# A change to a kernel

A Trainium2 kernel in raw Bass. Each change is traced through the code before it is run; then its result is given, and at the end why.

## The inputs

From the reference program:

~~~python
kernel_name = 'mk_xattn_seq_d4_seqx_r4_14c2b4'
~~~

The reference program's inputs, by name, type and shape:

~~~text
x: float32 [8, 256, 512]
ctx_2048: float32 [8, 256, 512]
mask_BxS2_ik0: int32 [8, 256]
L0_xattn_ln1_w: float32 [512]
L0_xattn_ln1_b: float32 [512]
L0_xattn_ln2_w: float32 [512]
L0_xattn_ln2_b: float32 [512]
L0_xattn_maa_x: float32 [512]
L0_xattn_maa_w1: float32 [512, 160]
L0_xattn_maa_w2: float32 [5, 32, 512]
L0_xattn_maa_stack: float32 [1, 5, 512]
L0_xattn_time_decay: float32 [512]
L0_xattn_td_w1: float32 [512, 64]
L0_xattn_td_w2: float32 [64, 512]
L0_xattn_u: float32 [32, 16, 1]
L0_xattn_Wr: float32 [512, 512]
L0_xattn_Wk: float32 [512, 512]
L0_xattn_Wv: float32 [512, 512]
L0_xattn_Wg: float32 [512, 512]
L0_xattn_Wo: float32 [512, 512]
L0_xattn_gn_w: float32 [512]
L0_xattn_gn_b: float32 [512]
L0_xattn_ffn_maa_k: float32 [512]
L0_xattn_ffn_maa_r: float32 [512]
L0_xattn_Wfk: float32 [512, 512]
L0_xattn_Wfr: float32 [512, 512]
L0_xattn_Wfv: float32 [512, 512]
L1_xattn_q_w: float32 [512, 512]
L1_xattn_q_b: float32 [512]
L1_xattn_kv_w: float32 [512, 1024]
L1_xattn_kv_b: float32 [1024]
L1_xattn_out_w: float32 [512, 512]
L1_xattn_out_b: float32 [512]
L1_xattn_postnorm_w: float32 [512]
L1_xattn_mlp_w1: float32 [512, 2048]
L1_xattn_mlp_b1: float32 [2048]
L1_xattn_mlp_w2: float32 [2048, 512]
L1_xattn_mlp_b2: float32 [512]
L2_xattn_ln1_w: float32 [512]
L2_xattn_ln1_b: float32 [512]
L2_xattn_ln2_w: float32 [512]
L2_xattn_ln2_b: float32 [512]
L2_xattn_maa_x: float32 [512]
L2_xattn_maa_w1: float32 [512, 160]
L2_xattn_maa_w2: float32 [5, 32, 512]
L2_xattn_maa_stack: float32 [5, 512]
L2_xattn_time_decay: float32 [512]
L2_xattn_decay_w1: float32 [512, 64]
L2_xattn_decay_w2: float32 [64, 512]
L2_xattn_faaaa: float32 [32, 16]
L2_xattn_Wr: float32 [512, 512]
L2_xattn_Wk: float32 [512, 512]
L2_xattn_Wv: float32 [512, 512]
L2_xattn_Wg: float32 [512, 512]
L2_xattn_Wo: float32 [512, 512]
L2_xattn_gn_w: float32 [512]
L2_xattn_gn_b: float32 [512]
L2_xattn_ffn_maa_k: float32 [512]
L2_xattn_ffn_maa_r: float32 [512]
L2_xattn_ffn_Wk: float32 [512, 512]
L2_xattn_ffn_Wr: float32 [512, 512]
L2_xattn_ffn_Wv: float32 [512, 512]
L3_xattn_w_q: float32 [512, 512]
L3_xattn_w_k: float32 [512, 512]
L3_xattn_w_v: float32 [512, 512]
L3_xattn_w_o: float32 [512, 512]
L3_xattn_alpha: float32 []
~~~

## The kernel

This version passes the check below. Parts that the changes do not touch are left out, as marked.

~~~python
import numpy as np
from contextlib import ExitStack
from dataclasses import dataclass
import concourse.bass as bass
from concourse import mybir
F32 = mybir.dt.float32
F32R = mybir.dt.float32r
I32 = mybir.dt.int32
ALU = mybir.AluOpType
ACT = mybir.ActivationFunctionType
AX = mybir.AxisListType.X
P = 128
E = 512
NC = E // P
B = 8
T = 256
TT = T // P
S = 16
HT = P // S
DM = 32
DD = 64
NG = 16
EPS = 1e-5
(LN1W, LN1B, MAAX, DECAY, BONUS, GNW, GNB, LN2W, LN2B, FMK, FMR) = range(11)
NPAR = 11
JOBS = (A_XK, G_PG, D_XT, A_PK, C_OT, D_FR, A_XV, D_FK, A_XW, A_PV, C_GNT, D_FV, A_XR, A_PD1, C_WO, A_PD2, A_PR,
        A_XG, F_XT, A_CF, F_W1) = range(21)
NJ = len(JOBS)
(E_XT, E_FR, E_FK, E_FV) = EARLY = tuple(range(21, 25))
KIND = {E_XT: D_XT, E_FR: D_FR, E_FK: D_FK, E_FV: D_FV}
LAST_JOBS = (G_PG, D_XT, C_OT, D_FR, C_GNT, C_WO, D_FK, D_FV, E_XT, E_FK, E_FR)
END_JOBS = (C_OT, D_FV, C_GNT, C_WO, E_XT, E_FK, E_FR, E_FV)
BUFFER = {A_XK: 0, G_PG: 1, D_XT: 0, A_PK: 1, C_OT: 0, D_FR: 1, A_XV: 0, D_FK: 1, A_XW: 0, A_PV: 1, C_GNT: 0, D_FV: 1,
          A_XR: 0, A_PD1: 1, C_WO: 0, A_PD2: 1, A_PR: 0, A_XG: 1, F_XT: 0, A_CF: 1, F_W1: 0}
LAST_BUFFER = {G_PG: 1, D_XT: 0, C_OT: 1, D_FR: 0, C_GNT: 1, C_WO: 1, D_FK: 0, D_FV: 1, E_XT: 0, E_FK: 1, E_FR: 0}
END_BUFFER = {D_FV: 1, C_OT: 0, C_GNT: 0, C_WO: 0, E_XT: 1, E_FK: 0, E_FR: 1, E_FV: 0}
BEHIND = {**{j: 2 for j in (D_XT, D_FR, D_FK, D_FV)}, **{j: 1 for j in (C_OT, C_GNT, C_WO)}, G_PG: 0,
          **{j: -1 for j in (A_XK, A_PK, A_XV, A_XW, A_PV, A_XR, A_PD1, A_PD2, A_PR, A_XG, A_CF)},
          **{j: -2 for j in (F_XT, F_W1)}, **{j: 1 for j in EARLY}}
EVACUATED = {A_XK: ("shift_mixed", 5, 1), G_PG: ("g", 1, 1), D_XT: ("mix2", 10, 10), A_PK: ("k", 1, 1),
             C_OT: ("gn_scaled", 1, 1), D_FR: ("gate2", 1, 1), A_XV: ("shift_mixed", 5, 2), D_FK: ("relu", 1, 1),
             A_XW: ("shift_mixed", 5, 3), A_PV: ("v", 1, 1), C_GNT: ("gated", 1, 1), D_FV: ("x_new", 1, 1),
             A_XR: ("shift_mixed", 5, 4), A_PD1: ("tanh_d", 4, 4), C_WO: ("x_mid", 1, 1), A_PD2: ("ew", 1, 1),
             A_PR: ("ruk", 1, 1), A_XG: ("shift_mixed", 5, 5), F_XT: ("mix0", 4, 4), A_CF: ("uv", 1, 1),
             F_W1: ("tanh1", 8, 8), E_XT: ("mix2", 10, 10), E_FR: ("gate2", 1, 1), E_FK: ("relu", 1, 1),
             E_FV: ("x_new", 1, 1)}
TURN = {A_XK: 0, A_XV: 1, A_XW: 2, A_XR: 3, A_XG: 4}
FIELD = {A_XK: 0, A_XV: 2, A_XW: 1, A_XR: 3, A_XG: 4}
FIELDS = (0, 2, 1, 3)
(V_LN2, V_NORM2, V_LN1, V_ROOT, V_SCALE, V_READ_O, GUEST) = range(100, 107)
PE_SLOTS = [[A_XK, G_PG], [D_XT, A_PK, C_OT], [], [D_FR], [A_XV], [D_FK], [A_XW], [A_PV, C_GNT], [],
            [D_FV, A_XR, A_PD1, C_WO], [], [A_PD2], [A_PR, A_XG], [F_XT, A_CF], [], [F_W1]]
ACT_SLOTS = [[], [G_PG, D_XT], [A_PK, C_OT], [D_FR], [], [D_FK], [], [A_PV, C_GNT], [], [], [A_PD1], [A_PD2],
             [A_PR, V_NORM2], [V_LN1], [F_XT], [F_W1]]
DVE_SLOTS = [[A_XK], [G_PG, D_XT], [], [V_ROOT, C_OT], [A_XV], [], [A_XW], [], [C_GNT], [D_FV, A_XR],
             [V_LN1, C_WO, V_LN2], [], [], [A_PR, A_XG], [F_XT], [A_CF]]
POOL_SLOTS = [[A_XK], [], [], [], [A_XV], [], [A_XW], [], [], [], [A_XR, V_LN2], [V_LN1], [], [A_XG], [], []]
PE_LAST = [[G_PG], [D_XT], [C_OT], [], [D_FR], [C_GNT], [C_WO, D_FK], [], [], [D_FV], [E_XT], [], [E_FK], [E_FR],
           [], []]
ACT_LAST = [[], [G_PG, D_XT], [C_OT], [], [D_FR], [C_GNT], [], [], [D_FK, V_NORM2], [], [], [E_XT], [], [E_FK],
            [E_FR], []]
DVE_LAST = [[], [G_PG], [D_XT], [V_ROOT, C_OT], [], [], [C_GNT], [], [C_WO], [V_LN2], [D_FV], [], [E_XT], [], [], []]
POOL_LAST = [[], [], [], [], [], [], [], [], [V_LN2], [], [], [], [], [], [], []]
PE_END = ([C_OT, D_FV, C_GNT, GUEST, C_WO, GUEST, GUEST, E_XT, GUEST, GUEST, E_FK, E_FR, E_FV, GUEST, GUEST, GUEST],
          [C_OT, D_FV, C_GNT, GUEST, C_WO, GUEST, E_XT, GUEST, GUEST, E_FK, E_FR, E_FV])
ACT_END = ([C_OT, C_GNT, GUEST, GUEST, V_NORM2, GUEST, E_XT, GUEST, GUEST, E_FK, E_FR, GUEST, GUEST, GUEST],
           [C_OT, C_GNT, GUEST, GUEST, V_NORM2, E_XT, GUEST, GUEST, E_FK, E_FR])
DVE_END = [V_ROOT, C_OT, D_FV, C_GNT, C_WO, V_LN2, E_XT, E_FV]
POOL_END = [V_LN2]
R_ON_POOL = (2, 4, 8, 9, 13, 14)
LAG = 2
# ... lines 72 to 84 stand in the diff
ROOT_STEPS = 2 + 3 * NEWTON
def up_to(n, per, k):
    return n * per + k
def wait(eng, sem, value):
    if not (isinstance(value, int) and value <= 0):
        eng.wait_ge(sem, value)
def wait_apart(eng, s, sem, value):
    if not (isinstance(value, int) and value <= 0):
        eng.wait_ge(sem, value)
        eng.nop().then_inc(s["parted"], 1)
def in_step(t, j):
    if j in EARLY:
        return t == B or t == B - 1 and j != E_FV
    if j in KIND.values() and j != D_FV:
        return 2 <= t < B
    return 0 <= t - BEHIND[j] < B and not (j == D_FV and t > B)
def order(t):
    return {B - 1: LAST_JOBS, B: END_JOBS}.get(t, JOBS)
def buffer(t, j):
    return {B - 1: LAST_BUFFER, B: END_BUFFER}.get(t, BUFFER).get(j)
def slots(st, g, table, last, end):
    if st.first_t == B:
        return end if g == LAG else []
    return (last if st.first_t == B - 1 else table)[g]
@dataclass
class Piece:
    t: int
    slot: int
    product: int
    made: int
    out: int = 0
    streamed: bool = False
    kind: int = 0
    batch: int = 0
    q: int = 0
    gw: int = 0
    home: str = ""
    load: int = 0
    weights: int = 0
    next_weights: tuple = ()
    next_batch: int = -1
def context_sem(home):
    return "guest_ctx" if home == "gc" else "guest_ctx" + home[-1]
def all_pieces():
    layers, made, out, gw, loads, weights = [], 0, 0, 0, dict(gc=0, e0=0, e1=0, xin0=0, xin1=0), 0
    for layer in range(2):
# ... lines 131 to 137 stand in the diff
                if product > 0:
                    listed.append(Piece(t, g, sum(p.product >= 0 for p in listed), made))
                else:
                    per = 4 if streamed else 2
                    u, batch = unit + i // per, (unit + i // per) // 2
                    home = CONTEXT_IN[layer].get(batch, "gc")
                    sem = context_sem(home)
# ... lines 145 to 155 stand in the diff
            here = [n for n in after if n.home == p.home]
            stream = [n for n in after if n.streamed]
            if here and here[0].batch != p.batch:
                p.next_batch = here[0].batch
            if p.streamed and stream:
                p.next_weights = (stream[0].kind, stream[0].q)
        layers.append(listed)
    return layers
PIECES = all_pieces()
class Step:
    def __init__(self, layer, t, u=None):
        self.first_t, self.layer = t, layer
        self.t = tt = t if u is None else u * 2 + t
        self.parity = t % 2
        self.u = 0 if u is None else u
        self.wkv = 0 <= t < B
        self.mid, self.end = 0 <= t - 1 < B, 0 <= t - 2 < B
        self.ahead, self.first = 0 <= t + 1 < B, 0 <= t + 2 < B
        made = sum(in_step(i, j) for i in range(-2, t) for j in (*JOBS, *EARLY)) + layer * B * NJ
        self.jobs = made if u is None else u * (2 * NJ) + made
    def n(self, behind):
        return self.t + (B * self.layer - behind)
    def pieces(self, slot=None):
        return [p for p in PIECES[self.layer] if p.t == self.first_t and slot in (None, p.slot)]
    def at(self, value, per):
        return value if isinstance(self.u, int) else self.u * per + value
    def job(self, j):
        jobs = order(self.first_t)
        return self.jobs + sum(in_step(self.first_t, i) for i in jobs[:jobs.index(j) + 1])
    def last_user(self, j):
        at = buffer(self.first_t, j)
        for back in range(3):
            jobs = order(self.first_t - back)
            for i in reversed(jobs[:jobs.index(j)] if back == 0 else jobs):
                if buffer(self.first_t - back, i) == at and in_step(self.first_t - back, i):
                    return i, back
        return None, 0
def pipeline(eng, layer, body):
    for t in (-2, -1, 0, 1):
        body(Step(layer, t))
    with eng.Fori(0, 2) as u:
        body(Step(layer, 2, u))
        body(Step(layer, 3, u))
    for t in (6, 7, 8):
        body(Step(layer, t))
def rwkv_layer(nc, layer, k, sems, w, x_src, x_dst, v_rows, guest=None, products=None):
    ident, stT, s0, red, centre, same = (k[n] for n in ("ident", "stT", "s0", "red", "centre", "same"))
    tag = f"r{layer}_"
    with ExitStack() as ctx:
        def sb(name, shape, dt=F32):
            return ctx.enter_context(nc.sbuf_tensor(tag + name, shape, dt))
        wr, wk, wv, wg, wo = (sb(n, [P, NC, E]) for n in ("wr", "wk", "wv", "wg", "wo"))
        wfk, wfr, wfv = (sb(n, [P, NC, E]) for n in ("wfk", "wfr", "wfv"))
        w1 = sb("w1", [P, NC, 5 * DM])
        td1 = sb("td1", [P, NC, DD])
        w2 = sb("w2", [P, 6, E // 2])
        par = sb("par", [P, NPAR, NC])
        derived = sb("derived", [P, 4, NC])
        corner = sb("corner", [P, 2, B, NC])
        decay = [sb(f"decay{i}", [P, NC, T + 1]) for i in range(2)]
        kT = [sb(f"kT{i}", [P, NC, T]) for i in range(2)]
        rT = [sb(f"rT{i}", [P, NC, T]) for i in range(2)]
        gT = [sb(f"gT{i}", [P, NC, T]) for i in range(2)]
        uv = [sb(f"uv{i}", [P, NC, T]) for i in range(2)]
        xr = [sb(f"xr{i}", [P, TT, E]) for i in range(2)]
        oP = sb("oP", [P, NC, T])
        ring = [sb(f"ring{i}", [P, 4, T]) for i in range(RING)]
        xin = [sb(f"xin{i}", [P, 1024]) for i in range(2)]
        sx, m0, m1, vb = (sb(n, [P, 1024]) for n in ("sx", "m0", "m1", "vb"))
        ext = sb("ext", [P, NC, T + 1])
        c0, c1, e0, e1 = (sb(n, [P, 1024]) for n in ("c0", "c1", "e0", "e1"))
        th = sb("th", [P, 6, T])
        sameu = sb("sameu", [P, NC, P])
        of_decay, of_gate = slice(0, DD), slice(DD, DD + DM)
        small = sb("small", [P, 336])
        gc, gw, gs = sb("gc", [P, NC, T]), sb("gw", [P, NC, P]), sb("gs", [P, T])
        norms = {w: (small[:, o:o + 12].rearrange("p (a b) -> p a b", a=2),
                     small[:, o + 16:o + 20].rearrange("p (a b) -> p a b", a=2),
                     small[:, o + 24:o + 26], small[:, o + 28:o + 30], small[:, o + 20:o + 22])
                 for w, o in (("1", 0), ("2", 32))}
        hvar = small[:, 64:128]
        hve = small[:, 128:192]
        hrs = small[:, 192:256]
        nhalf = k["nhalf"]
        def cm(x):
            return x[:, :].rearrange("p (c t) -> p c t", c=NC)
        def tm(x):
            return x[:, :].rearrange("p (s e) -> p s e", s=TT)
        D = k["D"]
        dcm = [d[:, :, :].rearrange("p b (c t) -> p (b c) t", t=T) for d in D]
        O, r_now = k["O"][0][:, 0:T], k["O"][1][:, 0:T]
        wrep, guest_bank = k["V"]
        pieces_here = PIECES[layer]
        if products:
            held = [(wo, wfr), (wfk, wfv)]
            product_out = [x[:, :].rearrange("p (o n) -> p o n", n=E) for x in (c0, c1, e0, e1)]
        context = dict(e0=cm(e0), e1=cm(e1), xin0=cm(xin[0]), xin1=cm(xin[1]), gc=gc[:, :, :])
        first_streamed = [p for p in pieces_here if p.streamed][0]
        def guest_weights(p):
            return ((wfk, wfv) if p.t < 2 else (wk, wv))[p.kind]
        def guest_stage(p):
            if p.streamed:
                return gs[:, :]
            return xr[1][:, p.out % 2, :] if p.t < 2 else m1[:, p.out % 2 * E:p.out % 2 * E + E]
        s = sems
        xs = x_src.rearrange("b (s p) e -> b p s e", p=P)
        xd = x_dst.rearrange("b (s p) e -> b p s e", p=P)
        def target(st, j):
            at = buffer(st.first_t, j)
            return D[at], dcm[at]
        def mixed_in(st, turn, behind=-1):
            return (m0, m1)[(turn + st.parity + behind + 1) % 2]
        with nc.Block() as block:
            @block.sync
            def _(sp):
                def load(sem, *pairs):
                    for dst, name in pairs:
                        sp.dma_start(dst[:, :, :], w[name].rearrange("(c p) n -> p c n", p=P)).then_inc(s[sem], 16)
                def load_x(st):
                    if st.wkv:
                        wait_apart(sp, s, s["tanh_d"], up_to(st.n(0), 4, 4))
                    wait_apart(sp, s, s["x_loaded"], up_to(st.n(-2), 16, 0))
                    sp.dma_start(tm(xin[st.parity]), xs[st.t + 2]).then_inc(s["x_loaded"], 16)
                def load_ahead():
                    sp.dma_start(w2[:, :, :], w["w2"]).then_inc(s["weights_a"], 16)
                    load("weights_a", (wk, "Wk"), (wv, "Wv"), (td1, "td1"), (wr, "Wr"), (wg, "Wg"))
                def load_wo_wfr():
                    load("weights_c", (wo, "Wo"), (wfr, "Wfr"))
                def load_wfk_wfv():
                    load("weights_d", (wfk, "Wfk"), (wfv, "Wfv"))
                def load_context(home, batch):
                    sp.dma_start(context[home], guest["ctxT"][batch]).then_inc(s[context_sem(home)], 16)
                def load_behind():
                    if products:
                        for pair, dsts in zip(products["weights"], held):
                            for dram, dst in zip(pair, dsts):
                                sp.dma_start(dst[:, :, :], dram.rearrange("(c p) n -> p c n", p=P)).then_inc(s["prod_w"], 16)
                    else:
                        load_wo_wfr()
                        load_guest_weights(wfk, wfv)
                    for home in ("e0", "e1", "gc"):
                        first = [p.batch for p in pieces_here if p.home == home]
                        if first:
                            load_context(home, first[0])
                    load_piece(first_streamed.kind, first_streamed.q)
                def load_guest_weights(*dsts):
                    for dst, name in zip(dsts, ("keys_w", "values_w")):
                        sp.dma_start(dst[:, :, :], guest[name]).then_inc(s["guest_w"], 16)
                def load_piece(kind, q):
                    sp.dma_start(gw[:, :, :], guest[("keys_w", "values_w")[kind]][:, :, q * P:(q + 1) * P])\
                        .then_inc(s["guest_gw"], 16)
                def store_product(p):
                    i = p.product
                    if i % 2 == 1:
                        wait_apart(sp, s, s["guest_read"], p.made + 1)
                        sp.dma_start(products["out"][i // 4][:, 2 * (i // 2 % 2):2 * (i // 2 % 2) + 2, :],
                                     product_out[i // 2]).then_inc(s["prod_stored"], 16)
# ... lines 313 to 319 stand in the diff
                    batch, q, sem = st.at(p.batch, 1), p.q, s[f"guest_out{p.out % 2}"]
                    wait_apart(sp, s, s["guest_made"], st.at(p.made + 1, 8))
                    if p.next_weights:
                        load_piece(*p.next_weights)
                    if p.next_batch >= 0:
                        load_context(p.home, st.at(p.next_batch, 1))
                    wait_apart(sp, s, s["guest_read"], st.at(p.made + 1, 8))
                    stage = guest_stage(p)
                    if not p.streamed and p.kind == 0:
                        sp.dma_start(guest["keys"][batch][:, 2 * q:2 * q + 2, :], stage.rearrange("p (o t) -> p o t", t=T))\
                            .then_inc(sem, 16)
                    elif not p.streamed:
                        sp.dma_start(guest["values"][batch][:, q, :], stage).then_inc(sem, 16)
                    elif p.kind == 0:
                        sp.dma_start(guest["keys"][batch][:, q, :], stage).then_inc(sem, 16)
# ... lines 335 to 341 stand in the diff
                    wait_apart(sp, s, s["v"], up_to(st.n(-1), 1, 1))
                    for c in range(NC):
                        for q in range(4):
                            rows = v_rows[1 - st.parity][c * P + q:c * P + q + 1, :]
                            to = bass.AP(rows.tensor, rows.offset + 1, [[4 * T, 4], [S * T, HT], [1, T - 1]])
                            sp.dma_start(to, cm(vb)[32 * q:32 * q + 32, c, 0:T - 1]).then_inc(s["v_stored"], 16)
                    wait_apart(sp, s, s["v_stored"], up_to(st.n(-1), 16 * 16, 16 * 16))
                def load_v(parity, g):
                    c, jg = g // 4, g % 4
                    rows = v_rows[parity][c * P + 4 * jg:c * P + 4 * jg + 1, :]
                    spread = bass.AP(rows.tensor, rows.offset, [[S * T, HT], [0, S], [1, 4 * T]])
                    sp.dma_start(ring[g % RING][:, :, :].rearrange("p j t -> p (j t)"), spread)\
                        .then_inc(s[f"v_ring{g % RING}"], 16)
                def body(st):
                    if st.first_t == -2:
                        sp.dma_start(par[:, :, :], w["par"]).then_inc(s["weights"], 16)
                        load("weights", (w1, "w1"))
                    if st.first:
                        load_x(st)
                    if st.first_t == -2:
# ... lines 362 to 370 stand in the diff
                        wait_apart(sp, s, s["k"], up_to(n, 1, 1))
                        wait_apart(sp, s, s["v"], up_to(n, 1, 1))
                        wait_apart(sp, s, s["tanh_d"], up_to(n, 4, 4))
                        load_guest_weights(wk, wv)
                        for home in ("xin0", "xin1"):
                            load_context(home, [p.batch for p in pieces_here if p.home == home][0])
                    if st.first_t == 0:
                        for p in pieces_here:
                            if p.t < 0:
                                store_piece(st, p)
                    if st.mid:
                        wait_apart(sp, s, s["x_stored"], up_to(st.n(1), 16, -16))
                        sp.dma_start(tm_(xr[1 - st.parity]), xs[st.t - 1]).then_inc(s["x_residual"], 16)
                    for g in range(NG):
                        if g == NG - RING and st.ahead:
                            store_v(st)
                        if st.wkv:
                            wait_apart(sp, s, s["reduced"], up_to(st.n(0), NG, g + 1))
                        if st.wkv and g + RING < NG:
                            load_v(st.parity, g + RING)
                        if st.ahead and g + RING >= NG:
                            load_v(1 - st.parity, g + RING - NG)
                        if st.end and g == STORE_AT:
                            wait_apart(sp, s, s["x_new"], up_to(st.n(2), 1, 1))
                            sp.dma_start(xd[st.t - 2], tm_(xr[st.parity])).then_inc(s["x_stored"], 16)
                        if st.wkv:
                            for p in st.pieces(g + 1):
                                store_piece(st, p)
                    late = PE_END[layer][PE_END[layer].index(E_FV):].count(GUEST)
                    if st.first_t == B:
                        for p in st.pieces()[:len(st.pieces()) - late]:
                            store_piece(st, p)
                    if st.first_t == B:
                        wait_apart(sp, s, s["x_new"], up_to(st.n(1), 1, 1))
                        sp.dma_start(xd[st.t - 1], tm_(xr[1 - st.parity])).then_inc(s["x_stored"], 16)
                        for p in st.pieces()[len(st.pieces()) - late:]:
                            store_piece(st, p)
                def tm_(x):
                    return x[:, :, :]
                pipeline(sp, layer, body)
                sp.wait_ge(s["x_stored"], up_to(layer, 16 * B, 16 * B))
                for i in range(2):
                    sp.wait_ge(s[f"guest_out{i}"], 16 * (pieces_here[-1].out + 1) // 2)
                if products:
                    sp.wait_ge(s["prod_stored"], 16 * 4)
            @block.tensor
            def _(pe):
                pe.wait_ge(s["zeros"], up_to(layer, 5, 5))
                def free(st, j):
                    i, back = st.last_user(j)
                    if i is not None:
                        sem, per, k_ = EVACUATED[i]
                        pe.wait_ge(s[sem], up_to(st.n(BEHIND[i] + back), per, k_))
                    return target(st, j)
                def transposes_cm(dst, src):
                    for c in range(NC):
                        for tt in range(TT):
                            m = pe.transpose(dst[:, c, tt * P:(tt + 1) * P], src[:, tt, c * P:(c + 1) * P], ident[:, :])
                    return m
                def product_cm(dst, wt, x):
                    for o in range(NC):
                        for c in range(NC):
                            m = pe.matmul(dst[:, o, :], wt[:, c, o * P:(o + 1) * P], x[:, c, :],
                                          start=(c == 0), stop=(c == NC - 1))
                    return m
                def product_tm(dst, wt, x):
                    for tt in range(TT):
                        for c in range(NC):
                            m = pe.matmul(dst[:, tt, :], x[:, c, tt * P:(tt + 1) * P], wt[:, c, :],
                                          start=(c == 0), stop=(c == NC - 1))
                    return m
                def from_both_halves(dst, f):
                    for i in range(2):
                        for half in range(2):
                            rows = slice(DD * half, DD * half + DD)
                            m = pe.matmul(dst[:, 2 * half + i, :], w2[rows, f, i * P:(i + 1) * P], th[rows, f, :],
                                          start=True, stop=True)
                    return m
                def dense(st, j):
                    dt_, dc = free(st, j)
# ... lines 451 to 455 left out
                    elif j == D_FR:
                        pe.wait_ge(s["mix2"], up_to(n, 10, 10 if early else 5))
                        m = product_tm(dt_, wfr, cm(e0))
                    elif j == D_FK:
                        if st.first_t == 2:
                            pe.wait_ge(s["weights_d"], up_to(layer, 16 * 2, 16 * 2))
                        pe.wait_ge(s["mix2"], up_to(n, 10, 5 if early else 10))
                        m = product_cm(dc, wfk, cm(e1))
                    elif j == D_FV:
                        pe.wait_ge(s["kk"], up_to(n, 1, 1))
                        m = product_tm(dt_, wfv, cm(e1))
# ... lines 467 to 475 left out
                    elif j == C_WO:
                        if st.first_t == 1:
# ... lines 478 to 517 left out
                def product(p):
                    i = p.product
# ... lines 520 to 528 left out
                def guest_piece(st, p):
                    if p.product >= 0:
                        return product(p)
                    q, x = p.q, context[p.home]
                    wait(pe, s["guest_read"], st.at(p.made, 8))
                    if p.streamed:
                        pe.wait_ge(s["guest_gw"], st.at(16 * (p.gw + 1), 16 * 8))
                    elif q == 0:
                        pe.wait_ge(s["guest_w"], 16 * 2 * p.weights)
                    if q == 0:
                        pe.wait_ge(s[context_sem(p.home)], st.at(16 * p.load, 16))
                    if not p.streamed and p.kind == 0:
                        for o in range(2):
                            m = keys_tile(guest_bank[:, o * T:(o + 1) * T], guest_weights(p), x, 2 * q + o)
                    elif not p.streamed:
                        for c in range(NC):
                            m = pe.matmul(guest_bank[:, :], x[:, c, q * P:(q + 1) * P], guest_weights(p)[:, c, :],
                                          start=(c == 0), stop=(c == NC - 1))
                    elif p.kind == 0:
                        m = keys_tile(guest_bank[:, 0:T], gw, x, 0)
                    else:
                        for tt in range(TT):
                            at = slice(tt * P, (tt + 1) * P)
                            for c in range(NC):
                                m = pe.matmul(guest_bank[:, at], x[:, c, at], gw[:, c, :],
                                              start=(c == 0), stop=(c == NC - 1))
                    m.then_inc(s["guest_made"], 1)
                def reduce_heads(st, g, behind):
                    c, jg = g // 4, g % 4
                    n = st.n(behind)
                    if jg == 0:
                        wait(pe, s["o_read"], up_to(n, NC, c))
                    on_pool = sum(i <= g for i in R_ON_POOL)
                    if g in R_ON_POOL:
                        pe.wait_ge(s["rs_pool"], up_to(n, len(R_ON_POOL), on_pool))
                    else:
                        pe.wait_ge(s["rs"], up_to(n, NG - len(R_ON_POOL), g + 1 - on_pool))
                    for q in range(4):
                        m = pe.matmul(O[32 * q:32 * q + 32, :], red[:, jg, :], ring[g % RING][:, q, :],
                                      start=(jg == 0), stop=(jg == 3))
                    m.then_inc(s["reduced"], 1)
                def body(st):
                    if st.first_t == -2:
                        pe.wait_ge(s["weights"], up_to(layer, 16 * 2, 16 * 2))
                        pe.wait_ge(s["ready"], up_to(layer, 14, 14))
                    if st.first_t == -1:
                        pe.wait_ge(s["weights_a"], up_to(layer, 16 * 6, 16 * 6))
                    ended = iter(st.pieces())
                    for g in range(NG):
                        if g >= LAG and st.wkv:
                            reduce_heads(st, g - LAG, 0)
                        if g < LAG and st.mid:
                            reduce_heads(st, g - LAG + NG, 1)
                        for j in slots(st, g, PE_SLOTS, PE_LAST, PE_END[layer]):
                            if j == GUEST:
                                guest_piece(st, next(ended))
                            elif in_step(st.first_t, j):
                                dense(st, j)
                        if st.first_t < B:
                            for p in st.pieces(g):
                                guest_piece(st, p)
                pipeline(pe, layer, body)
            @block.scalar
            def _(act):
                act.wait_ge(s["weights"], up_to(layer, 16 * 2, 16 * 2))
                act.wait_ge(s["zeros"], up_to(layer, 5, 5))
                act.wait_ge(s["ready"], up_to(layer, 14, 14))
                def normalise(st, n, which, x, out):
                    _, _, _, rstd, shift = norms[which]
                    act.wait_ge(s["rstd" + which], up_to(n, 4, 4))
                    for tt in range(TT):
                        act.activation(out[:, tt, :], x[:, tt, :], ACT.Identity, bias=shift[:, tt:tt + 1],
                                       scale=rstd[:, tt:tt + 1]).then_inc(s["normed" + which], 1)
                def dense(st, j):
                    if j in (V_LN1, V_NORM2):
                        if j == V_LN1 and st.first:
                            normalise(st, st.n(-2), "1", tm(xin[st.parity]), tm(xin[st.parity]))
                        if j == V_NORM2 and st.mid:
                            normalise(st, st.n(1), "2", xr[1 - st.parity], tm(c1))
                        return
                    if not in_step(st.first_t, j):
                        return
                    dt_, dc = target(st, j)
                    q, n = st.parity, st.n(BEHIND[j])
                    act.wait_ge(s["dense"], st.job(j))
# ... lines 614 to 621 stand in the diff
                                                   bias=par[:, LN2B, c:c + 1], scale=derived[:, 2 * i, c:c + 1])
                            m.then_inc(s["tmp2"], 1)
                    elif j == D_FR:
                        act.activation(tm(e0), dt_[:, :, :], ACT.Tanh, scale=0.5).then_inc(s["gate2"], 1)
                    elif j == D_FK:
                        act.activation(cm(e1), dc, ACT.Relu).then_inc(s["relu"], 1)
                        act.wait_ge(s["relu"], up_to(n, 1, 1))
                        act.activation(e1[:, :], e1[:, :], ACT.Square).then_inc(s["kk"], 1)
# ... lines 630 to 636 stand in the diff
                            m = act.activation(dc[:, c, :], dc[:, c, :], ACT.Identity,
                                               bias=par[:, GNB, c:c + 1], scale=par[:, GNW, c:c + 1])
                        m.then_inc(s["gn_affine"], 1)
                    elif j == F_XT:
                        for c in range(NC):
                            m = act.activation(dc[:, c, :], dc[:, c, :], ACT.Identity,
                                               bias=par[:, LN1B, c:c + 1], scale=par[:, LN1W, c:c + 1])
                        m.then_inc(s["affine1"], 1)
                        wait(act, s["mixed"], up_to(st.n(-1), 5, 5) if st.ahead else 0)
                        act.activation(ext[:, :, 0:1], stT[:, bass.ds(st.t + 2, 1), 1, :].rearrange("p a c -> p c a"),
                                       ACT.Copy).then_inc(s["ext"], 1)
                        act.wait_ge(s["affine1"], up_to(n, 1, 1))
                        act.activation(ext[:, :, 1:T + 1], dc, ACT.Copy).then_inc(s["ext"], 1)
                    elif j == F_W1:
                        for f in FIELDS:
                            for half in range(2):
                                act.activation(th[DD * half:DD * half + DM, f, :], dt_[f * DM:(f + 1) * DM, 0, 0:T],
                                               ACT.Tanh).then_inc(s["tanh1"], 1)
                    elif j == A_PK:
                        wait(act, s["kv"], up_to(n, NG, -NG))
                        act.activation(kT[1 - q][:, :, :], dc, ACT.Copy).then_inc(s["k"], 1)
                    elif j == A_PR:
                        wait(act, s["rs_pool"], up_to(n, len(R_ON_POOL), -len(R_ON_POOL)))
                        act.activation(rT[1 - q][:, :, :], dc, ACT.Copy).then_inc(s["r"], 1)
                    elif j == A_PD1:
                        for half in range(2):
                            act.activation(th[DD * half:DD * half + DD, 5, :], dt_[of_decay, 0, 0:T],
                                           ACT.Tanh).then_inc(s["tanh_d"], 1)
                        for half in range(2):
                            act.activation(th[DD * half:DD * half + DM, 4, :], dt_[of_gate, 0, 0:T],
                                           ACT.Tanh).then_inc(s["tanh_d"], 1)
                    elif j == A_PD2:
                        new = decay[1 - q][:, :, 1:T + 1]
                        for c in range(NC):
                            m = act.activation(new[:, c, :], dc[:, c, :], ACT.Exp, bias=par[:, DECAY, c:c + 1])
                        m.then_inc(s["ew"], 1)
                        act.wait_ge(s["ew"], up_to(n, 1, 1))
                        act.activation(new, new, ACT.Exp, scale=-1.0).then_inc(s["decay"], 1)
                    elif j == A_PV:
                        wait(act, s["uv"], up_to(n, 1, 0))
                        wait(act, s["v_stored"], up_to(n, 16 * 16, 0))
                        act.activation(cm(vb), dc, ACT.Copy).then_inc(s["v"], 1)
                    elif j == G_PG:
                        wait(act, s["gated"], up_to(n, 1, -1))
                        act.activation(gT[q][:, :, :], dc, ACT.Tanh, scale=0.5).then_inc(s["g_tanh"], 1)
                def read_piece(st, p):
                    act.wait_ge(s["guest_made"], st.at(p.made + 1, 8))
                    if p.product >= 0:
                        act.activation(product_out[p.product // 2][:, p.product % 2, :], guest_bank[:, :], ACT.Copy)\
                           .then_inc(s["guest_read"], 1)
                        return
                    stage = guest_stage(p)
                    if p.streamed:
                        wait(act, s[f"guest_out{(p.out + 1) % 2}"], st.at(16 * ((p.out + 1) // 2), 16 * 4))
                    else:
                        wait(act, s[f"guest_out{p.out % 2}"], 16 * (p.out // 2))
                    if p.kind == 0 and guest["bias"]:
                        tiles = 1 if p.streamed else 2
                        for o in range(tiles):
                            at, col = slice(o * T, o * T + T), tiles * p.q + o
                            m = act.activation(stage[:, at], guest_bank[:, at], ACT.Identity,
                                               bias=k["keys_bias"][:, col:col + 1])
                        m.then_inc(s["guest_read"], 1)
                    else:
                        m = act.activation(stage, guest_bank[:, 0:T] if p.streamed else guest_bank[:, :], ACT.Copy)
                        m.then_inc(s["guest_read"], 1)
                def next_decay(batch_parity, n, c):
                    if c == 0:
                        act.wait_ge(s["decay"], up_to(n, 1, 1))
                    wait(act, s["scanned"], up_to(n, 2 * NG, 8 * c))
                    act.activation(wrep[:, :].rearrange("p (j t) -> p j t", t=T),
                                   decay[batch_parity][:, c:c + 1, 0:T].broadcast_to([P, 2, T]),
                                   ACT.Copy).then_inc(s["wrep"], 1)
                def next_r(st, c):
                    n = st.n(0)
                    if c == 0:
                        act.wait_ge(s["r"], up_to(n, 1, 1))
                    wait(act, s["rs"], up_to(n, NG - len(R_ON_POOL), sum(i < 4 * c and i not in R_ON_POOL for i in range(NG))))
                    act.activation(r_now, rT[st.parity][:, c, :], ACT.Copy).then_inc(s["r_now"], 1)
                def body(st):
                    ended = iter(st.pieces())
                    for g in range(NG):
                        if st.first_t == -1 and g == FIRST_DECAY_AT:
                            next_decay(1 - st.parity, st.n(-1), 0)
                        if st.wkv and g % 4 == 0:
                            if g > 0 or st.first_t > 0:
                                next_decay(st.parity, st.n(0), g // 4)
                            next_r(st, g // 4)
                        if st.first_t < B:
                            for p in st.pieces(g - 1):
# ... lines 727 to 793 left out
            def _(dve):
                dve.wait_ge(s["weights"], up_to(layer, 16 * 2, 16 * 2))
# ... lines 796 to 829 left out
                def dense(st, j):
# ... lines 831 to 852 left out
                    if not in_step(st.first_t, j):
# ... lines 854 to 856 left out
                    if j in (D_XT, E_XT):
                        for i, e in ((1, e1), (0, e0)) if j == E_XT else ((0, e0), (1, e1)):
# ... lines 859 to 866 left out
                    elif j in (D_FV, E_FV):
# ... lines 868 to 870 left out
                        dve.scalar_tensor_tensor(out=dt_[:, :, :], in0=tm(e0), scalar=1.0, in1=dt_[:, :, :],
# ... lines 872 to 875 left out
                    elif j == C_OT:
                        dve.wait_ge(s["hrs"], up_to(n, ROOT_STEPS, ROOT_STEPS))
                        if in_step(st.first_t, D_XT):
# ... lines 879 to 968 left out
class LatentStep:
    def __init__(self, n, u=None):
# ... lines 971 to 973 left out
        self.first, self.last = n == 0, n == B
# ... lines 975 to 1589 left out
RWKV_SEMS = """weights weights_a weights_c weights_d zeros ready dense k r v uv ruk decay ew tanh_d tanh1 shift_mixed mixed g g_tanh
# ... lines 1591 to 1600 left out
prod_w prod_stored""".split()
def four_layers(nc, t, out):
    scratch = [nc.dram_tensor(f"x_after_{i}", [B, T, E], F32, kind="Internal").ap() for i in range(3)]
    with ExitStack() as ctx:
# ... lines 1605 to 1618 left out
        keys_w, values_w = (nc.dram_tensor(n, [P, NC, E], F32, kind="Internal").ap() for n in ("keys_w", "values_w"))
# ... lines 1620 to 1642 left out
        rwkv_layer(nc, 0, k, s, rw(0), t["x"], scratch[0], v_rows,
# ... lines 1644 to 1646 left out
                   products=dict(weights=((t["x_wk"], t["x_wq"]), (t["x_wv"], t["x_wo"])), out=(keys_w, values_w)))
# ... lines 1648 to 1707 left out
~~~

## The check

Each version is built for the chip and then run in the instruction-level simulator with its race detector on. The run must end, and the outputs must be finite and agree with the reference within bounds. A version can fail by a data race, a semaphore race, a deadlock, NaN or inf, wrong values, a read of memory that it has not written, or a refusal by the build. The simulator fills memory that was never written with NaN and refuses most reads of bytes that still belong to an earlier tile.

## Change 1, to the kernel above

~~~diff
--- before.py
+++ after.py
@@ -72,13 +72,12 @@
 READ_AFTER = 2
 STORE_AT = 12
 FIRST_DECAY_AT = 13
-GUEST_SLOTS = ({0: (3, 6, 10, 14), 1: (1, 3, 6, 8, 10, 11, 13, 14), 2: (2, 8, 10, 14), 6: (1, 2, 4, 6, 8, 10, 13, 14),
-                7: (1, 3, 5, 8, 11, 14), B: range(8)},
+GUEST_SLOTS = ({1: (2, 4, 6, 8, 12, 14), 2: (2, 8, 10, 14), 6: (2, 8, 10, 14), 7: (1, 3, 5, 7, 9, 11, 13, 14), B: range(8)},
                {0: (2, 4, 6, 8, 10, 14), 1: (2, 4, 6, 8, 10, 14), 2: (2, 8, 10, 14), 6: (2, 8, 10, 14),
                 7: (1, 3, 5, 8, 11, 14), B: range(4)})
-PRODUCT_SLOTS = ({-1: (13, 14), 0: (2, 5, 8, 11), 1: (2, 5)}, {})
-STREAMED = (range(0, 7), range(2, 7))
-CONTEXT_IN = ({5: "xin1", 6: "xin0"}, {0: "e0", 1: "e1", 2: "e0", 6: "xin0", 7: "xin1"})
+PRODUCT_SLOTS = ({-1: (13, 14), 0: (2, 3, 5, 8, 10, 11)}, {})
+STREAMED = range(2, 7)
+CONTEXT_IN = ({4: "xin0", 5: "xin1", 7: "xin0"}, {0: "e0", 1: "e1", 2: "e0", 6: "xin0", 7: "xin1"})
 RING = 8
 LEAD = 3
 NEWTON = 3
@@ -131,7 +130,7 @@
         listed, unit, held = [], 0, {}
         for t in range(-1, B + 1):
             like = 2 if 2 <= t < 6 else t
-            streamed = t in STREAMED[layer]
+            streamed = t in STREAMED
             slots_ = sorted([(g, i, -1) for i, g in enumerate(GUEST_SLOTS[layer].get(like, ()))] +
                             [(g, i, 1) for i, g in enumerate(PRODUCT_SLOTS[layer].get(t, ()))])
             for g, i, product in slots_:
@@ -145,11 +144,11 @@
                     if held.get(home) != batch:
                         held[home], loads[sem] = batch, loads.get(sem, 0) + 1
                     listed.append(Piece(t, g, -1, made, out, streamed, u % 2, batch, i % per, gw, home, loads[sem],
-                                        0 if streamed else weights + (1 if layer == 0 or t < 2 else 2)))
+                                        0 if streamed else weights + (1 if t < 2 else 2)))
                     out, gw = out + 1, gw + streamed
                 made += 1
             unit += len(GUEST_SLOTS[layer].get(like, ())) // (4 if streamed else 2)
-        weights += 1 + layer
+        weights += 2
         guests = [p for p in listed if p.product < 0]
         for p in guests:
             after = [n for n in guests if n.out > p.out]
@@ -313,7 +312,7 @@
                     if i == 3:
                         load_wo_wfr()
                     if i == 7:
-                        load_wfk_wfv()
+                        load_guest_weights(wfk, wfv)
                 def store_piece(st, p):
                     if p.product >= 0:
                         return store_product(p)
@@ -335,7 +334,7 @@
                     else:
                         sp.dma_start(guest["values"][batch][:, :, q * P:(q + 1) * P],
                                      stage.rearrange("p (s n) -> p s n", n=P)).then_inc(sem, 16)
-                    if not products and (p.t, p) == (1, st.pieces()[-1]):
+                    if (p.t, p) == (1, st.pieces()[-1]):
                         load_wfk_wfv()
                 def store_v(st):
                     sp.wait_ge(s["v_edge"], 16)
@@ -362,9 +361,9 @@
                         load_ahead()
                     if st.first_t == -1:
                         load_behind()
-                    if not products and st.first_t == 2:
+                    if st.first_t == 2:
                         for i in range(2):
-                            last = max(p.out for p in pieces_here if p.t < 2 and p.out % 2 == i)
+                            last = max(p.out for p in pieces_here if p.t < 2 and p.product < 0 and p.out % 2 == i)
                             wait_apart(sp, s, s[f"guest_out{i}"], 16 * (last // 2 + 1))
                     if st.first_t == B - 1:
                         n = st.n(0)
@@ -614,8 +613,6 @@
                     early, j = j in EARLY, KIND.get(j, j)
                     if j == D_XT:
                         wait(act, s["x_new"], up_to(n, 1, 0))
-                        if products and st.first_t == 2:
-                            act.wait_ge(s["prod_stored"], 16 * 4)
                         for i, e in ((1, e1), (0, e0)) if early else ((0, e0), (1, e1)):
                             for c in range(NC):
                                 m = act.activation(cm(e)[:, c, :], dc[:, c, :], ACT.Identity,
@@ -630,7 +627,7 @@
                     elif j == C_OT:
                         wait(act, s["x_mid"], up_to(n, 1, 0))
                         if products and st.first_t == 1:
-                            act.wait_ge(s["prod_stored"], 16 * 2)
+                            act.wait_ge(s["prod_stored"], 16 * 4)
                         act.activation(tm(c0), dt_[:, :, :], ACT.Square).then_inc(s["squared"], 1)
                     elif j == C_GNT:
                         for c in range(NC):
~~~

### Trace

1. Hunks in order.
   - Tables: layer 0 `GUEST_SLOTS`, `PRODUCT_SLOTS`, `STREAMED` and `CONTEXT_IN` (`xin0`, `xin1`, `gc`), with effects on `guest_out*`, `guest_made`, `guest_gw` and `guest_ctx*`.
   - `streamed = t in STREAMED`.
   - `Piece.weights` and `weights += 2`: the `guest_w` targets.
   - `store_product`, i == 7: loads guest weights into `wfk`, `wfv`.
   - `store_piece`: `load_wfk_wfv` after the last t = 1 piece, now in layer 0 too.
   - Step 2: the `guest_out` waits now apply to layer 0, ahead of the `xr[1]` load.
   - ACT `D_XT`: the `prod_stored` wait is removed.
   - ACT `C_OT`: the wait goes from 32 to 64.

2. Layer 0 units. t=1 has 6 slots at 2 per unit: units 0, 1, 2 (batches 0, 0, 1). t=2..5 have one streamed unit each: units 3..6 (batches 1, 2, 2, 3). t=6 is unit 7 (batch 3). t=7 has 8 slots: units 8..11 (batches 4, 4, 5, 5). t=8 has 8 pieces: units 12..15 (batches 6, 6, 7, 7). Sixteen units give keys and values for 8 batches. `PE_END[0]` and `ACT_END[0]` each hold 8 `GUEST` entries, which matches `range(8)`.

3. Does the rolled loop still advance correctly? The t=2 slot runs unit 3 (kind 1, batch 1) and then unit 5 (kind 1, batch 2). The t=3 slot runs unit 4 (kind 0, batch 2) and then unit 6 (kind 0, batch 3). `st.at(p.batch, 1)` gives exactly these. Each trip has 8 pieces, so `st.at(p.made + 1, 8)` and `16 * 8` for `guest_gw` hold. Four stores per parity per trip match `16 * 4`.

4. Contexts. `gc` loads batch 0 in `load_behind`, batch 1 after the t=1 slot 8 piece, batch 2 after t=2, batch 3 after t=4 and batch 6 after t=6. The PE waits for loads 1, 2 (t=1 slot 12), 2 then 3 at t=2, 3 then 4 at t=3, 4 at t=6 and 5 at t=8. Each rolled wait grows by 16 per trip and each trip makes one load: `next_batch` is set only on the last t=2 piece, while the t=3 piece is followed by the same batch. The counts agree.

5. `xin0` takes batch 4 and `xin1` batch 5 at the head of t=7. Could x data still be needed there? The last `load_x` is at t=5 (`st.first`), and F_XT for batch 7 also ends there. SP waits on `k`, `v` and `tanh_d` of batch 7 before loading, and those follow that F_XT. Batch 7 goes into `xin0` after the last batch 4 piece, behind `guest_made`. `guest_ctx0` counts 1 and 2 in layer 0. Layer 1 expects 3 for `e0`, because `loads` carries on. Closed.

6. `gw`. `first_streamed` is now t=2, kind 1, q 0, and `load_behind` loads it at t=-1. No t<2 piece is streamed, so no `next_weights` overwrites it. Twenty streamed pieces use 20 loads, and layer 1 starts with load 21. The t=3 tail names kind 1, q 0, which is right for t=4 and for t=6 alike.

7. `guest_w`. Layer 0 loads 32 at i == 7 and 32 at t=7. The waits are 32 at t=1 and 64 at t=7 and 8. Layer 1 starts from `weights` = 2, waits 96 and then 128, and loads once in `load_behind` and once at t=7. The counts agree.

8. Does the i == 7 load read a DRAM tensor that the store above it is still writing? The product outputs are called `keys_w` and `values_w`, and no `prod_stored` wait stands between. The Trainium skill says that a DMA reading what an earlier one wrote needs that DMA's completion semaphore. Layer 0's `guest` dictionary is in lines left out. However, the passing code's `load_behind` reads `guest["keys_w"]` at t=-1, before even product 1 is stored, and uses it at t=0 slot 3. It loads values by t=1, before product 7. Had these been the product outputs, those loads would have read unwritten bytes. The passing run therefore shows that layer 0's guest tensors are other tensors. The suspicion closes on that deduction.

9. Writes over `wfk`, `wfv`. Products 4..7 read them. Product 7 sits at t=0 slot 11, and SP waits `guest_read` of `p.made + 1` before the new load, so the matmuls have ended. PE then waits `guest_w` >= 32 at t=1 slot 2. The real weights load after the t=1 slot 14 piece, behind its `guest_made` wait. D_FK at t=2 waits `weights_d` >= 32, which one `load_wfk_wfv` supplies. D_FV follows it on PE. `wo`, `wfr` reload at i == 3, now t=0 slot 3, under the same `guest_read` wait.

10. Staging. For t<2 it is `xr[1]`. At t=1 the residual load fills `xr[1 - 1]` = `xr[0]`, and V_NORM2 reads `xr[0]`. The `xr[1]` load comes at t=2. Before it SP waits `guest_out0` for out 4, 16 * 3, and `guest_out1` for out 5, 16 * 3. Six stores give exactly 48 on each. Within t=1, out n waits 16 * (n // 2), which covers out n-2. Closed.

11. Streamed outs run 6..25, t=7 has 26..33 and t=8 has 34..41. Out 6 waits `guest_out1` >= 48. Out 26, into `m1`, waits `guest_out0` >= 208, which is outs 0..24 even. The final wait is 16 * 42 // 2 = 336 on each, 21 stores per parity. Layer 1 starts at 42, still even. `m1` has no mixing job after t=6, since `A_X*` need t+1 < 8. Its readers precede the first t=7 piece on PE.

12. Product buffers `c0`, `c1`, `e0`, `e1`. All four stores are issued during t=0: i=1 at its head, i=3, 5, 7 at g = 2, 7, 10. ACT C_OT at t=1 waits 64, the full count, so all four DMAs have landed. D_XT first runs at t=2 on the same ACT stream, after that wait, so its writes of `e0` and `e1` stay ordered. V_NORM2 writes `c1` at t=1 slot 12, after C_OT at slot 2. The DVE lines after `tmp2` are left out and unchanged.

13. Can anything wait in a ring? Product 7 at t=0: SP at g=10 waits for ACT at g=12, which first needs `scanned` of 24, groups 0..11. `load_v` for group 11 was issued at g=3 and group 15 at g=7, so DVE is not starved. C_OT's 64 is already issued. At t=7, PE piece 9 waits for the read of piece 7 at ACT g=8. That read comes before the printed slot 8 V_NORM2, going by the visible order of the loop. Piece 9 follows D_FV, whose `kk` comes from ACT slot 8. Piece 13 follows E_FR, whose `mix2` comes from DVE slot 12. Piece 14 waits for the read at ACT g=14, and ACT needs only out n-2 stored, slot 11 at SP g=10. SP's `x_new` wait at g=12 needs DVE slot 10. No cycle appears.

14. No tensor grows and no new instruction form appears; non-streamed stages of 512 columns are [P, E] from one guest bank.

15. No fault is found. The riskiest new access is the guest weight load into `wfk`, `wfv` at product 7. Its destination is closed by `wait_apart(sp, s, s["guest_read"], p.made + 1)` and its source by the deduction of step 8. The moved `e0`/`e1` protection closes on C_OT's `16 * 4`. The forecast is a pass, with the remaining doubt in the lines left out.

Verdict before the run: it passes the check (chance of passing: 85 in 100).

### Result

The version passed the check. It also gave the right result on a Trainium2 chip.

## Why change 1 passed

A near version failed with a semaphore race:

~~~text
SemaphoreRace: Activation (I-3514) waits for semaphore $249 s_prod_stored >= 32, which can be met by SP (I-137) (incremented it to 16), SP (I-149) (incremented it to 32) and also by SP (I-169) (incremented it to 48), SP (I-202) (incremented it to 64): on hardware the wait may pass after either.
~~~

From that version to this one:

~~~diff
--- before.py
+++ after.py
@@ -614,6 +614,4 @@
                     if j == D_XT:
                         wait(act, s["x_new"], up_to(n, 1, 0))
-                        if products and st.first_t == 2:
-                            act.wait_ge(s["prod_stored"], 16 * 4)
                         for i, e in ((1, e1), (0, e0)) if early else ((0, e0), (1, e1)):
                             for c in range(NC):
@@ -630,5 +628,5 @@
                         wait(act, s["x_mid"], up_to(n, 1, 0))
                         if products and st.first_t == 1:
-                            act.wait_ge(s["prod_stored"], 16 * 2)
+                            act.wait_ge(s["prod_stored"], 16 * 4)
                         act.activation(tm(c0), dt_[:, :, :], ACT.Square).then_inc(s["squared"], 1)
                     elif j == C_GNT:
~~~

The change puts all six layer 0 pieces of step 0 that `PRODUCT_SLOTS` names at slots `(2, 3, 5, 8, 10, 11)`, so SP issues all four product stores during step 0. Each adds 16 to `prod_stored`. ACT's `C_OT` at step 1 overwrites `c0`, which the early products fill.

The near version still waited there for `16 * 2`. The message names the result: the wait for 32 can be met by SP (I-137) and (I-149), but also by (I-169) and (I-202), which raise the count to 48 and 64. The deciding rule is in the message and in the Trainium skill's DMA page: DMAs in flight together can fill one semaphore's count in any order, so an intermediate value does not say which data landed.

In the passing kernel before the change, two of the eight products sat at step 1, slots 2 and 5. The store of the last pair was then issued later, and the same `16 * 2` passed; which order kept the third store apart rests partly on lines left out.

This version waits for `16 * 4` in `C_OT`. That is the full count, so every increment is needed and none can stand in for another. ACT runs `D_XT` of step 2 after it, so writes to `e0` and `e1` remain behind all four stores although their own wait is gone.

The trace in hindsight. The forecast was right. Step 12 decided it: "C_OT at t=1 waits 64, the full count", with `D_XT` later on the same engine. It did not spell out that 32 would be ambiguous here, which is what the near version shows. Step 13's "ACT needs only out n-2 stored, slot 11 at SP g=10" holds for the read of the t=7 piece of slot 14: that piece is the eighth, so n-2 is the sixth, slot 11, which SP stores at g=10. The read at ACT g=14 is that of the slot 13 piece, whose n-2 is slot 9, stored at SP g=8; the deadlock check closes for both. Step 8 rested on a deduction, since layer 0's guest dictionary is left out; the pass settles that doubt for the check, as it does the ring question of step 13.

To carry over. When DMA stores that share one semaphore are moved earlier, recount how many are in flight at each wait on it: a wait for part of the count is unsafe once a later store can add to it while ordered neither after the wait nor after the increments that the wait counts, while a wait for the full count holds.
